# A change to a kernel

A Trainium2 kernel in Tile. Each change is traced through the code before it is run; then its result is given, and at the end why.

## The inputs

From the reference program:

~~~python
kernel_name = 'mk_xattn_seq_d2_seqx_r4_f62b4f'
~~~

The reference program's inputs, by name, type and shape:

~~~text
x: float32 [8, 256, 512]
ctx_2048: float32 [8, 256, 512]
mask_1x1xSxS2_fc1: float32 [1, 1, 256, 256]
mask_Bx1xSxS2_ff1: float32 [8, 1, 256, 256]
L0_xattn_ln1_s: float32 [512]
L0_xattn_ln1_b: float32 [512]
L0_xattn_w_qkv: float32 [512, 1536]
L0_xattn_b_qkv: float32 [1536]
L0_xattn_w_ao: float32 [512, 512]
L0_xattn_b_ao: float32 [512]
L0_xattn_ln2_s: float32 [512]
L0_xattn_ln2_b: float32 [512]
L0_xattn_w_q: float32 [512, 512]
L0_xattn_b_q: float32 [512]
L0_xattn_w_kv: float32 [512, 1024]
L0_xattn_b_kv: float32 [1024]
L0_xattn_w_co: float32 [512, 512]
L0_xattn_b_co: float32 [512]
L0_xattn_ln3_s: float32 [512]
L0_xattn_ln3_b: float32 [512]
L0_xattn_w1: float32 [512, 2048]
L0_xattn_b1: float32 [2048]
L0_xattn_w2: float32 [2048, 512]
L0_xattn_b2: float32 [512]
L1_xattn_ln1_w: float32 [512]
L1_xattn_ln1_b: float32 [512]
L1_xattn_ln2_w: float32 [512]
L1_xattn_ln2_b: float32 [512]
L1_xattn_maa_x: float32 [512]
L1_xattn_maa_w1: float32 [512, 160]
L1_xattn_maa_w2: float32 [5, 32, 512]
L1_xattn_maa_stack: float32 [1, 5, 512]
L1_xattn_time_decay: float32 [512]
L1_xattn_td_w1: float32 [512, 64]
L1_xattn_td_w2: float32 [64, 512]
L1_xattn_u: float32 [32, 16, 1]
L1_xattn_Wr: float32 [512, 512]
L1_xattn_Wk: float32 [512, 512]
L1_xattn_Wv: float32 [512, 512]
L1_xattn_Wg: float32 [512, 512]
L1_xattn_Wo: float32 [512, 512]
L1_xattn_gn_w: float32 [512]
L1_xattn_gn_b: float32 [512]
L1_xattn_ffn_maa_k: float32 [512]
L1_xattn_ffn_maa_r: float32 [512]
L1_xattn_Wfk: float32 [512, 512]
L1_xattn_Wfr: float32 [512, 512]
L1_xattn_Wfv: float32 [512, 512]
~~~

## The kernel

This version passes the check below. Parts that the changes do not touch are left out, as marked.

~~~python
from contextlib import ExitStack, nullcontext
import concourse.bass as bass
import concourse.tile as tile
from concourse import mybir
from concourse._compat import with_exitstack
F32 = mybir.dt.float32
F32R = mybir.dt.float32r
AF = mybir.ActivationFunctionType
ALU = mybir.AluOpType
AX = mybir.AxisListType
PSUM = bass.MemoryType.PSUM
DRAM = bass.MemoryType.DRAM
I32 = mybir.dt.int32
P = 128
D = 512
KC = 4
T = 256
EPS = 1e-5
CV = {}
_at = 0
for _n, _w in (
    ("ln1s", 4), ("ln1b", 4), ("bqkv", 12), ("ln2s", 4), ("ln2b", 4), ("bq", 4), ("bkv", 8),
    ("ln3s", 4), ("ln3b", 4), ("b1", 16), ("n1w", 4), ("n1b", 4), ("n2w", 4), ("n2b", 4),
    ("maax", 4), ("stack", 20), ("fmk", 4), ("fmr", 4), ("gnw", 4), ("gnb", 4),
):
    CV[_n] = (_at, _w)
    _at += _w
NCV = _at
RV = {n: i for i, n in enumerate(("bao", "bco", "b2", "td"))}
def slots(text):
    r = {}
    for item in text.split():
        name, at = item.split(":")
        r[name] = []
        for part in at.split(","):
            lo, _, hi = part.partition("-")
            r[name] += [f"{lo[0]}{i}" for i in range(int(lo[1:]), int((hi or lo)[1:]) + 1)]
    return r
SLOTS = {
    "attn": slots(
        "x:a0,a1 xr:a2 y:a3 u:a4-a7 s:a8-a11 v:a12,a13 ch:a14 cl:a15 stk:a16-a21 "
        "w:a16-a23 w1:d1,d3 e:b0-b3 pt:a22-a25 rb:b9 mc:d0,d1 mn:d2,d3 row:b8 sums:c0 mx:c1 rs_:c2 rsp:c3 cp:c4,c6"
    ),
    "mlp": slots("w:a8-a11 x:a0,a1 xr:a2 y:a3 u:a4-a7 hf:a12,a13 hid:a16-a23 row:b8"),
    "time": slots(
        "w:a24,a25 x:a0 xs:a4-a7 y:a3 s:a8-a11 m2h:d0 m2g:a14,a15 n:b0,b1 d2:b9 m1:d1 xn:d2 xa:d3,a13 xb:d5 "
        "in:a16-a19 ob:a12 vm:a20,a21 r0t:a22 sts:a23 on_:a2 "
        "ks:b2,b3 X:a24,a25 A:a1 sq:b8 cm:c2 gr:c3 dts:c6 s0t:c7"
    ),
    "chan": slots(
        "w:a6,a7 yn:a0,d1 g:d3 x4:a14 x5:a15 s:a8-a11,a3,a13 xs:a4,a5 kk:a6,a7 rr:b0,b1 kf:d0,d2"
    ),
}
SEQ = (
    "a0 b0 a1 e0 c0 b1 a2 e1 c1 d0 b2 a3 e2 c2 d1 b3 a4 e3 c3 d2 b4 a5 e4 c4 d3 b5 a6 e5 c5 d4 b6 a7 e6 c6 b7 "
    "e7 p0 o0 p1 t0 o1 d5 c7 p2 k0 r0 t1 v0 o2 p3 k1 r1 d6 t2 v1 o3 p4 k2 r2 t3 v2 o4 p5 k3 r3 d7 "
    "t4 v3 o5 p6 k4 r4 t5 v4 o6 p7 k5 r5 t6 v5 o7 k6 r6 t7 v6 k7 r7 v7"
)
BANKS = {
    "attn": slots("mm:k0,k1 sc:k2,k3 tr:k4,k5 cx:k6,k7"),
    "mlp": slots("tp:k4,k5 o:k0-k3 out:k6,k7"),
    "time": slots("tp:k2,k3 o:k0,k1 lo:k4 wtp:k5 up:k6,k7"),
    "chan": slots("tp:k2,k4 o:k5 o2:k1,k3,k0"),
}
AT = {
    "a": -0.5, "b": -8.75, "e": 1.8, "c": -9.5, "d": -9.3,
    "t": 6.5, "v": 7.65, "o": 5.8, "p": 4.9, "k": 7.05, "r": 7.2,
}
PACE = 1000
def r32(ap):
    return ap.bitcast(F32)
@with_exitstack
def block_kernel(ctx: ExitStack, tc: tile.TileContext, a: dict, out: bass.AP):
    nc = tc.nc
    NB = out.shape[0]
    V, S, G, TE = nc.vector, nc.scalar, nc.gpsimd, nc.tensor
    const = ctx.enter_context(tc.tile_pool(name="const", bufs=1))
    dram = ctx.enter_context(tc.tile_pool(name="dram", bufs=1, space=DRAM))
    wpool = ctx.enter_context(tc.tile_pool(name="w", bufs=4))
    wst = ctx.enter_context(tc.tile_pool(name="wst", bufs=2))
    wk = ctx.enter_context(tc.tile_pool(name="wk", bufs=1))
    psp = ctx.enter_context(tc.tile_pool(name="ps", bufs=1, space=PSUM))
    w = wst.tile([P, D], F32, name="w")
    nc.sync.dma_start(out=w[:, 0:P], in_=a["ident"])
    identr = const.tile([P, P], F32R, name="ident")
    V.tensor_copy(identr, w[:, 0:P])
    ident = r32(identr)
    cv = const.tile([P, NCV], F32, name="cv")
    nc.sync.dma_start(out=cv, in_=a["cvec"])
    pm = const.tile([P, 4], F32, name="pm")
    nc.sync.dma_start(out=pm, in_=a["pmask"])
    hl = const.tile([P, 2], F32, name="hl")
    nc.sync.dma_start(out=hl, in_=a["hilo"])
    pick = const.tile([8, P], F32R, name="pick")
    w = wst.tile([P, D], F32, name="w")
    nc.sync.dma_start(out=w[0:8, 0:P], in_=a["pick"])
    V.tensor_copy(pick, w[0:8, 0:P])
    nhalf = const.tile([P, 2], F32, name="nhalf")
    G.memset(nhalf, -0.5)
    def c(name, i):
        at, _ = CV[name]
        return cv[:, at + i : at + i + 1]
    phase, turn = [""], {}
    def wt(name, shape, dt=F32):
        tag = name
        if name in SLOTS[phase[0]]:
            tags = SLOTS[phase[0]][name]
            i = turn.get((phase[0], name), 0)
            turn[phase[0], name] = i + 1
            tag = tags[i % len(tags)]
        return wk.tile(shape, dt, name=name, tag=tag)
    def bank(kind, shape):
        kind = {"attn": {"tp": "mm", "o": "mm", "out": "mm"}, "time": {"mp": "tp"}}.get(phase[0], {}).get(kind, kind)
        tags = BANKS[phase[0]][kind]
        i = turn.get((phase[0], kind, "bank"), 0)
        turn[phase[0], kind, "bank"] = i + 1
        return psp.tile(shape, F32, name=kind, tag=tags[i % len(tags)])
    def load_row(name, tag="row"):
        t = wt(tag, [P, D])
        nc.sync.dma_start(out=t, in_=a["rvec"][RV[name] : RV[name] + 1, :].broadcast_to([P, D]))
        return t
    def centred(w, n, m=None):
        m = wt("cm", [P, n]) if m is None else m
        w3 = w.rearrange("p (h j) -> p h j", j=16)
        V.tensor_reduce(m, w3, AX.X, ALU.add)
        V.scalar_tensor_tensor(w3, m.unsqueeze(2).broadcast_to([P, n, 16]), -1.0 / 16.0, w3, ALU.mult, ALU.add)
    def load_unit(src, tag="w", centre=False, heads=False):
        hi, lo = wpool.tile([P, KC, D], F32R, name="whi"), wpool.tile([P, KC, D], F32R, name="wlo")
        n = 2 if SLOTS[phase[0]][tag][0][0] == "a" else 1
        for k in range(0, KC, n):
            w = wt(tag, [P, n, D])
            if heads:
                for i in range(4):
                    nc.sync.dma_start(out=w[32 * i : 32 * i + 32, 0, :], in_=src[P * i + 32 * k : P * i + 32 * k + 32, :])
            else:
                nc.sync.dma_start(out=w, in_=src[k * P : (k + n) * P, :].rearrange("(k p) d -> p k d", p=P))
            if centre:
                centred(w.rearrange("p k d -> p (k d)"), n * 32)
            S.copy(hi[:, k : k + n, :], w)
            V.tensor_tensor(lo[:, k : k + n, :], w, r32(hi[:, k : k + n, :]), ALU.subtract)
        return hi, lo
    def by_heads(name, i):
        t = wt("cp", [P, KC])
        for hm in range(4):
            for hc in range(4):
                nc.sync.dma_start(out=t[32 * hc : 32 * hc + 32, hm : hm + 1], in_=c(name, i + hc)[32 * hm : 32 * hm + 32, :])
        return t
    latest = [None]
    def mm3(o, ah, al, bh, bl, first, last):
        TE.matmul(o, ah, bh, start=first, stop=False)
        TE.matmul(o, ah, bl, start=False, stop=False)
        latest[0] = TE.matmul(o, al, bh, start=False, stop=last)
    def layernorm(x, xn=None, act=False):
        st = wt("st", [P, 2, 6])
        mv = wt("mv", [P, 2, 2])
        for t in range(2):
            V.bn_stats(st[:, t, :], x[:, t, :])
            V.bn_aggr(mv[:, t, :], st[:, t, :])
        rstd = wt("rstd", [P, 2])
        G.tensor_scalar(rstd, mv[:, :, 1], EPS, None, ALU.add)
        G.tensor_tensor(rstd, rstd, nhalf, ALU.pow)
        xn = x if xn is None else xn
        if act:
            nm = wt("nm", [P, 2])
            S.activation(nm, mv[:, :, 0], AF.Copy, scale=-1.0)
            for t in range(2):
                S.activation(nm[:, t : t + 1], nm[:, t : t + 1], AF.Copy, scale=rstd[:, t : t + 1])
                S.activation(xn[:, t, :], x[:, t, :], AF.Identity, bias=nm[:, t : t + 1], scale=rstd[:, t : t + 1])
            return xn
        for t in range(2):
            V.tensor_scalar(xn[:, t, :], x[:, t, :], mv[:, t, 0:1], rstd[:, t : t + 1], ALU.subtract, ALU.mult)
        return xn
    def to_t(xn, emit, kind="tp", behind=nullcontext):
        for k2 in range(2):
            tp = bank(kind, [P, 2, T])
            for kk in range(2):
                for t in range(2):
                    with behind():
                        latest[0] = TE.transpose(tp[:, kk, t * P : (t + 1) * P], xn[t][:, (2 * k2 + kk) * P : (2 * k2 + kk + 1) * P], ident)
            emit(k2, tp)
    def both(x):
        return [x[:, t, :] for t in range(2)]
    def split(y, eng=None, tag="s"):
        hi = wt(tag, [P, KC, T], F32R)
        lo = wt(tag, [P, KC, T], F32R)
        S.copy(hi, y)
        (eng or V).tensor_tensor(lo, y, r32(hi), ALU.subtract)
        return hi, lo
    def split_t(x, tag="s"):
        hi = wt(tag, [P, KC, T], F32R)
        lo = wt(tag, [P, KC, T], F32R)
        def emit(k2, tp):
            sl = slice(2 * k2, 2 * k2 + 2)
            S.copy(hi[:, sl, :], tp)
            V.tensor_tensor(lo[:, sl, :], tp, r32(hi[:, sl, :]), ALU.subtract)
        to_t(both(x), emit)
        return hi, lo
    def affine_t(xn, y, sname, bname):
        def emit(k2, tp):
            for kk in range(2):
                k = 2 * k2 + kk
                S.activation(y[:, k, :], tp[:, kk, :], AF.Identity, bias=c(bname, k), scale=c(sname, k))
        to_t(both(xn), emit)
        return y
    def ln_t(x, sname, bname):
        return split(affine_t(layernorm(x), wt("y", [P, KC, T]), sname, bname), G, "u")
    def proj_t(w, xt, emit, kind="o", noc=4, pairs=False):
        (wh, wl), (xh, xl) = w, xt
        for o2 in range(noc // 2):
            o = bank(kind, [P, 2, T])
            for oo in range(2):
                oc = 2 * o2 + oo
                cs = slice(oc * P, (oc + 1) * P)
                for k in range(KC):
                    mm3(o[:, oo, :], wh[:, k, cs], wl[:, k, cs], xh[:, k, :], xl[:, k, :], k == 0, k == KC - 1)
                if not pairs:
                    emit(oc, o[:, oo, :])
            if pairs:
                emit(slice(2 * o2, 2 * o2 + 2), o)
    def proj_n(ws, xts, emit, kind="o"):
        for t in range(2):
            ts = slice(t * P, (t + 1) * P)
            o = bank(kind, [P, D])
            n = len(ws)
            for u in range(n):
                (wh, wl), (xh, xl) = ws[u], xts[u]
                for k in range(KC):
                    mm3(o, xh[:, k, ts], xl[:, k, ts], wh[:, k, :], wl[:, k, :], u == 0 and k == 0, u == n - 1 and k == KC - 1)
            emit(t, o)
    def tok(ap):
        return ap.rearrange("(t p) d -> p t d", p=P)
    def load_x(src, tag):
        x = wt(tag, [P, 2, D])
        nc.sync.dma_start(out=x, in_=tok(src))
        return x
    def add_row(x, r):
        for t in range(2):
            G.tensor_tensor(x[:, t, :], x[:, t, :], r, ALU.add)
    def residual_out(ws, xts, base, dst):
        proj_n(ws, xts, lambda t, o: V.tensor_tensor(base[:, t, :], o, base[:, t, :], ALU.add), "out")
        nc.sync.dma_start(out=tok(dst), in_=base)
    def dtile(name, shape):
        return dram.tile(shape, F32, name=name)
    def mask_terms(src):
        m = wst.tile([P, D], F32, name="w").rearrange("p (t k) -> p t k", t=2)
        nc.sync.dma_start(out=m, in_=src.rearrange("(t p) k -> p t k", p=P))
        mc = wt("mc", [P, 2, T])
        mn = wt("mn", [P, 2, T])
        G.tensor_scalar(mc, m, -1.0 / (32.0 ** 0.5), None, ALU.mult)
        G.tensor_scalar(mn, m, 1.0, -10000.0, ALU.subtract, ALU.mult)
        return mc, mn
    def qk_t(w, xt, bname, b0):
        hi = wt("s", [P, KC, T], F32R)
        lo = wt("s", [P, KC, T], F32R)
        def emit(oc, o):
            S.activation(hi[:, oc, :], o, AF.Identity, bias=c(bname, b0 + oc))
            V.scalar_tensor_tensor(lo[:, oc, :], o, c(bname, b0 + oc), r32(hi[:, oc, :]), ALU.add, ALU.subtract)
        proj_t(w, xt, emit)
        return hi, lo
    def v_n(w, xt):
        v = wt("v", [P, 2, D])
        proj_n([w], [xt], lambda t, o: S.copy(v[:, t, :], o))
        return v
    def stack(q, k):
        qs, ks = [], []
        for hm in range(4):
            for t, parts, got in ((q, (0, 0, 1, 1), qs), (k, (0, 1, 0, 1), ks)):
                d = wt("stk", [P, KC, T], F32R)
                for i, part in enumerate(parts):
                    nc.sync.dma_start(out=r32(d)[32 * i : 32 * i + 32], in_=r32(t[part])[32 * hm : 32 * hm + 32])
                got.append(d)
        return qs, ks
    def attend(qs, ks, v, mc, mn, cp):
        hi = wt("ch", [P, KC, T], F32R)
        lo = wt("cl", [P, KC, T], F32R)
        for h2 in range(2):
            cx = bank("cx", [P, 2, T])
# ... lines 278 to 302 left out
                def product(kk, hc):
                    h = 4 * hc + hm
                    return TE.matmul(cx[32 * hc : 32 * hc + 32, kk2, :], v[:, kk, 32 * h : 32 * h + 32], pts[hc][:, kk, :], start=kk == 0, stop=kk == 1)
# ... lines 306 to 335 left out
    x2 = [dtile(f"x2_{b}", [T, D]) for b in range(NB)]
    x2p = [dtile(f"x2p_{b}", [T, D]) for b in range(NB)]
    x3 = [dtile(f"x3_{b}", [T, D]) for b in range(NB)]
    x5 = [dtile(f"x5_{b}", [T, D]) for b in range(NB)]
    gt = [dtile(f"gt_{b}", [P, KC, T]) for b in range(NB)]
    yg = [dtile(f"yg_{b}", [T, D]) for b in range(NB)]
    W = {}
    class SelfAttention:
        slots = "attn"
        def a(self, b, _):
            x = load_x(a["x"][b], "x")
            if b == 0:
                for i, n in enumerate(("q", "k", "v")):
                    W[0, n] = load_unit(a["wqkv"][:, i * D : (i + 1) * D])
                W["mask"] = mask_terms(a["smask"][0, 0])
            return ln_t(x, "ln1s", "ln1b")
        def b(self, b, xt):
            q = qk_t(W[0, "q"], xt, "bqkv", 0)
            k = qk_t(W[0, "k"], xt, "bqkv", 4)
            s = stack(q, k)
            return s, v_n(W[0, "v"], xt)
        def c(self, b, got):
            if b == 0:
                W[0, "o"] = load_unit(a["wao"], "w1", heads=True)
                W[0, "cp"] = by_heads("bqkv", 8)
            s, v = got
            return attend(*s, v, *W["mask"], W[0, "cp"])
        def d(self, b, cx):
            if b == 0:
                W[0, "row"] = load_row("bao")
            x = load_x(a["x"][b], "xr")
            add_row(x, W[0, "row"])
            residual_out([W[0, "o"]], [cx], x, x1[b])
    class CrossAttention:
        slots = "attn"
        def a(self, b, _):
            if b == 0:
                W[1, "k"] = load_unit(a["wkv"][:, 0:D], "w1")
                W[1, "v"] = load_unit(a["wkv"][:, D : 2 * D], "w1")
                W[1, "q"] = load_unit(a["wq"], "w1")
            et = split_t(load_x(a["ctx"][b], "x"), "u")
            return et, ln_t(load_x(x1[b], "x"), "ln2s", "ln2b")
        def b(self, b, got):
            et, xt = got
            mask = mask_terms(a["cmask"][b, 0])
            k = qk_t(W[1, "k"], et, "bkv", 0)
            v = v_n(W[1, "v"], et)
            q = qk_t(W[1, "q"], xt, "bq", 0)
            return mask, stack(q, k), v
        def c(self, b, got):
            if b == 0:
                W[1, "o"] = load_unit(a["wco"], "w1", heads=True)
                W[1, "cp"] = by_heads("bkv", 4)
            mask, s, v = got
            return attend(*s, v, *mask, W[1, "cp"])
        def d(self, b, cx):
            if b == 0:
                W[1, "row"] = load_row("bco")
            x = load_x(x1[b], "xr")
            add_row(x, W[1, "row"])
            residual_out([W[1, "o"]], [cx], x, x2[b])
    class Mlp:
        slots = "mlp"
        def __init__(self, half):
            self.half = half
        def a(self, b, _):
            h0 = self.half * 1024
            if b == 0:
                self.w1 = [load_unit(a["w1"][:, h0 + u * D : h0 + (u + 1) * D]) for u in range(2)]
            return ln_t(load_x(x2[b], "x"), "ln3s", "ln3b")
        def b(self, b, xt):
            return xt
        def c(self, b, xt):
            h0 = self.half * 1024
            if b == 0:
                self.w2 = [load_unit(a["w2"][h0 + u * D : h0 + (u + 1) * D, :]) for u in range(2)]
            hs = []
            for u in range(2):
                hf = wt("hf", [P, KC, T])
                hh = wt("hid", [P, KC, T], F32R)
                hl = wt("hid", [P, KC, T], F32R)
                def emit(oc, o):
                    S.activation(hf[:, oc, :], o, AF.Gelu_apprx_tanh, bias=c("b1", self.half * 8 + u * 4 + oc))
                    V.tensor_copy(hh[:, oc, :], hf[:, oc, :])
                    V.tensor_tensor(hl[:, oc, :], hf[:, oc, :], r32(hh[:, oc, :]), ALU.subtract)
                proj_t(self.w1[u], xt, emit)
                hs.append((hh, hl))
            return hs
        def d(self, b, hs):
            x = load_x((x2p if self.half else x2)[b], "xr")
            if self.half == 0:
                if b == 0:
                    self.row = load_row("b2")
                add_row(x, self.row)
            residual_out(self.w2, hs, x, x2p[b] if self.half == 0 else x3[b])
    last = [None]
    def behind():
        return nullcontext() if last[0] is None else tc.issue_after(last[0].ins)
    def shifted(xc, st, b, sx):
        G.tensor_tensor(sx[:, :, 1:], xc[:, :, : T - 1], xc[:, :, 1:], ALU.subtract)
        G.tensor_tensor(sx[:, :, 0:1], st[:, :, b : b + 1], xc[:, :, 0:1], ALU.subtract)
        return sx
    def heads(ap):
        return ap.rearrange("p t (h j) -> p (t h) j", j=16)
    def to_dram(src, dst, t):
        nc.sync.dma_start(out=dst[:, t * P : (t + 1) * P, :].rearrange("e p d -> p e d"), in_=src.rearrange("p (e d) -> p e d", e=8))
    def staged(shape):
        return wst.tile(shape, F32, name="w")
    class TimeMix:
        slots = "time"
        def a(self, b, _):
            if b == 0:
                for n in "gkvr":
                    W[n] = load_unit(a["w" + n], centre=n == "v")
                W["st1"] = wt("st1", [P, KC, NB])
                nc.sync.dma_start(out=W["st1"], in_=a["st1"])
                self.weights()
                ones5 = wt("n", [P, 5, 32])
                G.memset(ones5, 0.0)
                G.memset(ones5[:, :, 0:2], 1.0)
                self.xn = wt("xn", [P, 5, 4, 32], F32R)
                S.copy(self.xn[:, :, 3, :], ones5)
            xc = affine_t(layernorm(load_x(x3[b], "x"), act=True), wt("xs", [P, KC, T]), "n1w", "n1b")
            sx = shifted(xc, W["st1"], b, wt("xs", [P, KC, T]))
            xn = self.xn
            xs_ = [wt("xa", [P, 4, T], F32R), wt("xb", [P, 1, T], F32R)]
            for t in range(2):
                ts = slice(t * P, (t + 1) * P)
                lo_ps = bank("lo", [P, 160])
                for k in range(KC):
                    TE.matmul(lo_ps, xc[:, k, ts], W["m1"][:, k, :], start=k == 0, stop=False)
                for k in range(KC):
                    TE.matmul(lo_ps, sx[:, k, ts], W["m1x"][:, k, :], start=False, stop=k == KC - 1)
                tf = lo_ps.rearrange("p (f j) -> p f j", f=5)
                S.activation(tf, tf, AF.Tanh)
                S.copy(xn[:, :, 0, :], tf)
                S.copy(xn[:, :, 1, :], tf)
                V.tensor_tensor(xn[:, :, 2, :], tf, r32(xn[:, :, 0, :]), ALU.subtract)
                for i, (f0, n) in enumerate(((0, 4), (4, 1))):
                    tp = bank("lo", [P, n, P])
                    for ff in range(n):
                        TE.transpose(tp[:, ff, :].bitcast(F32R), xn[:, f0 + ff].rearrange("p r j -> p (r j)"), identr)
                    S.copy(xs_[i][:, :, ts], tp)
            return xc, sx, xs_
        def weights(self):
            md = wt("m1", [P, KC, 384])
            W["m1"], W["m1x"], W["d1"] = md[:, :, 0:160], md[:, :, 160:320], md[:, :, 320:384]
            nc.sync.dma_start(out=W["m1"], in_=a["maa1"].rearrange("(k p) n -> p k n", p=P))
            nc.sync.dma_start(out=W["d1"], in_=a["td1"].rearrange("(k p) n -> p k n", p=P))
            for k in range(KC):
                V.tensor_scalar(W["m1x"][:, k, :], W["m1"][:, k, :], c("maax", k), None, ALU.mult)
            W["m2"] = []
            for g in range(3):
                w2 = wt(("m2h", "m2g", "m2g")[g], [P, (1, 2, 2)[g], D], F32R)
                for i in range((1, 2, 2)[g]):
                    f = (0, 1, 3)[g] + i
                    W["m2"].append(w2[:, i, :])
                    w = wst.tile([P, D], F32, name="w")
                    G.memset(w, 0.0)
                    for r in range(3):
                        nc.sync.dma_start(out=w[32 * r : 32 * r + 32, :], in_=a["maa2"][32 * f : 32 * f + 32, :])
                    for r in range(2):
                        nc.sync.dma_start(out=w[96 + r : 97 + r, :], in_=a["stackr"][f : f + 1, :])
                    S.copy(w2[:, i, :], w)
                    wl = wst.tile([P, D], F32, name="w")
                    V.tensor_tensor(wl, w, r32(w2[:, i, :]), ALU.subtract)
                    V.tensor_scalar(w2[:, i, :], r32(w2[:, i, :]), hl[:, 0:1], None, ALU.mult)
                    V.scalar_tensor_tensor(w2[:, i, :], wl, hl[:, 1:2], r32(w2[:, i, :]), ALU.mult, ALU.add)
            W["d2"] = wt("d2", [P, D])
            nc.sync.dma_start(out=W["d2"][0:64, :], in_=a["td2"])
            nc.sync.dma_start(out=W["d2"][64:65, :], in_=a["rvec"][RV["td"] : RV["td"] + 1, :])
            W["ubc"] = wt("ubc", [P, 64])
            nc.sync.dma_start(out=W["ubc"], in_=a["ubc"])
        def mixed(self, got, f, emit):
            xc, sx, xs_ = got
            for k2 in range(2):
                mp = bank("mp", [P, 2, T])
                for kk in range(2):
                    cs = slice((2 * k2 + kk) * P, (2 * k2 + kk + 1) * P)
                    TE.matmul(mp[:, kk, :], W["m2"][f][:, cs], xs_[f // 4][:, f % 4, :], start=True, stop=True)
                ks = slice(2 * k2, 2 * k2 + 2)
                V.tensor_tensor(mp, mp, sx[:, ks, :], ALU.mult)
                emit(ks, mp, xc[:, ks, :])
        def mixed_split(self, got, f):
            hi = wt("s", [P, KC, T], F32R)
            lo = wt("s", [P, KC, T], F32R)
            def emit(ks, mp, xc):
                V.tensor_tensor(mp, mp, xc, ALU.add)
                S.copy(hi[:, ks, :], mp)
                V.tensor_tensor(lo[:, ks, :], mp, r32(hi[:, ks, :]), ALU.subtract)
            self.mixed(got, f, emit)
            return hi, lo
        def project(self, got, f, name, b):
            dst = dtile(f"{name}_{b}", [8, T, 64])
            def emit(t, o):
                n = wt("n", [P, D])
                S.copy(n, o)
                to_dram(n, dst, t)
            proj_n([W[name]], [self.mixed_split(got, f)], emit)
            return dst
        def b(self, b, got):
            def emit_g(ks, o):
                th = wt("n", [P, 2, T])
                S.activation(th, o, AF.Tanh, scale=0.5)
                V.scalar_tensor_tensor(th, th, 1.0, o, ALU.add, ALU.mult)
                nc.sync.dma_start(out=gt[b][:, ks, :], in_=th)
            proj_t(W["g"], self.mixed_split(got, 4), emit_g, pairs=True)
            return got, self.project(got, 0, "k", b)
        def e(self, b, got):
# ... lines 545 to 565 left out
            return rd, kd, vd, wd
        def n_tile(self, src, t, name=None):
            n_ = wt(name, [P, D]) if name else staged([P, D])
            nc.sync.dma_start(out=n_.rearrange("p (e d) -> p e d", e=8), in_=src[:, t * P : (t + 1) * P, :].rearrange("e p d -> p e d"))
            return n_
        def c(self, b, got):
            rd, kd, vd, wd = got
            def from_dram(src):
                d_ = wt("in", [P, 16, 64])
                nc.sync.dma_start(out=d_, in_=src.rearrange("e (c t) d -> (e c) t d", t=16))
                return d_
# ... lines 577 to 582 left out
            A = wt("A", [P, 16, 16, 4])
            def part(t, s_, dims):
                return bass.AP(A.tensor, A.offset + 64 * t + 4 * s_, [A.ap[0], *dims])
            X = wt("X", [P, 1024])
# ... lines 587 to 590 left out
            for m in (1, 2, 4, 8):
                nb = 8 // m
                R, K, Wd = (z.rearrange("p (n u) d -> p n u d", n=nb) for z in (rb, kb, wb))
                if m < 4:
                    for i in range(m):
                        X = wt("X", [P, 1024])[:, 0:512]
# ... lines 597 to 603 left out
                else:
                    ni = 16 // m
                    for n in range(nb):
                        for i in range(0, m, ni):
                            t0, s0 = (2 * n + 1) * m + i, 2 * n * m
                            X = wt("X", [P, 1024])
# ... lines 610 to 622 left out
            for t in range(16):
                n = t + 1
                Y = wt("X", [P, 1024])[:, : 64 * n] if t else ob[:, 0, :]
# ... lines 626 to 631 left out
                if t:
                    V.tensor_reduce(ob[:, t, :], Y.rearrange("p (d s) -> p d s", s=n), AX.X, ALU.add)
            def back(src, name):
                dst = dtile(f"{name}_{b}", [8, T, 64])
                nc.sync.dma_start(out=dst.rearrange("e (c t) d -> (e c) t d", t=16), in_=src)
                return dst
# ... lines 638 to 640 left out
        def d(self, b, got):
# ... lines 642 to 654 left out
            ks = [self.n_tile(ksd, t, "ks") for t in range(2)]
# ... lines 656 to 690 left out
            for q in range(4):
# ... lines 692 to 701 left out
                for par in range(2):
                    V.scalar_tensor_tensor(ov, op.rearrange("p t g j c -> p (t g) j c")[:, :, :, par], pm[:, 2 + par : 3 + par], ov, ALU.mult, ALU.add)
            oh = heads(o)
            gn = bank("up", [P, 3, 64])
            for t in range(2):
                sq = wt("sq", [P, D])
                S.activation(sq, o[:, t, :], AF.Square)
                V.tensor_reduce(gn[:, 0, 32 * t : 32 * t + 32], sq.rearrange("p (h j) -> p h j", j=16), AX.X, ALU.add)
            r = rsqrt(gn)
            V.tensor_tensor(oh, oh, r.unsqueeze(2).broadcast_to([P, 64, 16]), ALU.mult)
            nc.sync.dma_start(out=tok(yg[b]), in_=o)
    def rsqrt(gn):
        h, v, y = (gn[:, i, :] for i in range(3))
        r = wt("gr", [P, 64])
        V.tensor_scalar(v, h, 1.0 / 16.0, EPS, ALU.mult, ALU.add)
        V.tensor_scalar(h, v, -0.5, None, ALU.mult)
        V.tensor_scalar(y.bitcast(I32), v.bitcast(I32), 1, None, ALU.logical_shift_right)
        V.tensor_scalar(r.bitcast(I32), y.bitcast(I32), -1.0, 1597463007.0, ALU.mult, ALU.add)
        for i in range(3):
            V.tensor_tensor(y, h, r, ALU.mult)
            V.tensor_tensor(y, y, r, ALU.mult)
            V.scalar_tensor_tensor(v if i == 2 else r, y, 1.5, r, ALU.add, ALU.mult)
        return v
    def in_turn(unit):
        with behind():
            unit()
        last[0] = latest[0]
    def scaled(tp, k2, nm):
        for kk in range(2):
            k = 2 * k2 + kk
            S.activation(tp[:, kk, :], tp[:, kk, :], AF.Identity, bias=c(nm + "b", k), scale=c(nm + "w", k))
        return slice(2 * k2, 2 * k2 + 2)
    def parts():
        return wt("s", [P, KC, T], F32R), wt("s", [P, KC, T], F32R)
    def split_ps(hl_, ks, ps):
        S.copy(hl_[0][:, ks, :], ps)
        V.tensor_tensor(hl_[1][:, ks, :], ps, r32(hl_[0][:, ks, :]), ALU.subtract)
    class ChannelMix:
        slots = "chan"
        def __init__(self):
            self.yt, self.xr, self.xk, self.rr, self.kk = ({} for _ in range(5))
        def p(self, b):
            if b == 0:
                for n in ("o", "fk", "fr", "fv"):
                    W[n] = load_unit(a["w" + n])
                W["st0"] = wt("st0", [P, KC, NB])
                nc.sync.dma_start(out=W["st0"], in_=a["st0"])
            yn = wt("yn", [P, 2, D])
            nc.sync.dma_start(out=yn, in_=tok(yg[b]))
            g = wt("g", [P, KC, T])
            nc.sync.dma_start(out=g, in_=gt[b])
            self.yt[b] = yt = parts()
            def gated(k2, tp):
                ks = scaled(tp, k2, "gn")
                V.scalar_tensor_tensor(tp, tp, 0.5, g[:, ks, :], ALU.mult, ALU.mult)
                split_ps(yt, ks, tp)
            to_t(both(yn), gated)
        def o(self, b):
            x4 = load_x(x3[b], "x4")
            in_turn(lambda: proj_n([W["o"]], [self.yt.pop(b)], lambda t, o: V.tensor_tensor(x4[:, t, :], o, x4[:, t, :], ALU.add), "o2"))
            self.yn = layernorm(x4, wt("yn", [P, 2, D]), act=True)
            nc.sync.dma_start(out=tok(x5[b]), in_=x4)
        def t(self, b):
            self.xr[b], self.xk[b] = xr, xk = parts(), parts()
            def mixes(k2, tp):
                ks = scaled(tp, k2, "n2")
                both_ = wt("xs", [P, 2, 2, T])
                xc, sx = both_[:, 0], both_[:, 1]
                S.copy(xc, tp)
                V.tensor_tensor(sx[:, :, 1:], tp[:, :, : T - 1], xc[:, :, 1:], ALU.subtract)
                V.tensor_tensor(sx[:, :, 0:1], W["st0"][:, ks, b : b + 1], tp[:, :, 0:1], ALU.subtract)
                for nm, y, hl_ in (("fmr", bank("o", [P, 2, T]), xr), ("fmk", tp, xk)):
                    for kk in range(2):
                        V.scalar_tensor_tensor(y[:, kk, :], sx[:, kk, :], c(nm, 2 * k2 + kk), tp[:, kk, :], ALU.mult, ALU.add)
                    split_ps(hl_, ks, y)
            in_turn(lambda: to_t(both(self.yn), mixes))
        def r(self, b):
            self.rr[b] = rr = [wt("rr", [P, D]) for t in range(2)]
            in_turn(lambda: proj_n([W["fr"]], [self.xr.pop(b)], lambda t, o: S.activation(rr[t], o, AF.Tanh, scale=0.5), "o2"))
        def k(self, b):
            kh = wt("kk", [P, KC, T], F32R)
            kl = wt("kk", [P, KC, T], F32R)
            self.kk[b] = kh, kl
            def emit3(ks, o):
                kf = wt("kf", [P, 2, T])
                S.activation(kf, o, AF.Relu)
                V.scalar_tensor_tensor(o, o, 0.0, kf, ALU.max, ALU.mult)
                S.copy(kh[:, ks, :], o)
                V.tensor_tensor(kl[:, ks, :], o, r32(kh[:, ks, :]), ALU.subtract)
            in_turn(lambda: proj_t(W["fk"], self.xk.pop(b), emit3, "o2", pairs=True))
        def v(self, b):
            rr, x4 = self.rr.pop(b), load_x(x5[b], "x5")
            def emit4(t, o):
                V.scalar_tensor_tensor(o, rr[t], 1.0, o, ALU.add, ALU.mult)
                V.scalar_tensor_tensor(x4[:, t, :], o, 0.5, x4[:, t, :], ALU.mult, ALU.add)
            in_turn(lambda: proj_n([W["fv"]], [self.kk.pop(b)], emit4, "o2"))
            nc.sync.dma_start(out=tok(out[b]), in_=x4)
    jobs = [(ph, b) for ph in (SelfAttention(), CrossAttention(), Mlp(0), Mlp(1)) for b in range(NB)]
    tm, cm = TimeMix(), ChannelMix()
    got = {}
    def run(ph, stage, b, key):
        phase[0] = ph.slots
        got[key] = getattr(ph, stage)(b, got.get(key))
    seq = SEQ.split()
    def mix(n):
        for _ in range(min(n, len(seq))):
            stage, b = seq[0][0], int(seq.pop(0)[1:])
            if not base:
                base.append(tc.cur_priority)
            with tc.high_priority(tc.cur_priority - base[0] - int(PACE * (b + AT[stage]))):
                if stage in "potrkv":
                    phase[0] = cm.slots
                    getattr(cm, stage)(b)
                else:
                    run(tm, stage, b, ("t", b))
    base = []
    for i in range(-2, len(jobs) + 1):
        for stage, j in (("c", i), ("d", i - 1), ("b", i + 1), ("a", i + 2)):
            if 0 <= j < len(jobs):
                ph, b = jobs[j]
                run(ph, stage, b, j)
        if i >= len(jobs) - 2:
            mix(1 + (i == len(jobs) - 1))
    mix(len(seq))
def _arrays(inp):
    import numpy as np
# ... lines 828 to 831 left out
    cvec = np.concatenate(
        [cols(v) for v in (
            l0("ln1_s"), l0("ln1_b"), l0("b_qkv"), l0("ln2_s"), l0("ln2_b"), l0("b_q"), l0("b_kv"),
            l0("ln3_s"), l0("ln3_b"), l0("b1"), l1("ln1_w"), l1("ln1_b"), l1("ln2_w"), l1("ln2_b"),
            l1("maa_x"), l1("maa_stack"), l1("ffn_maa_k"), l1("ffn_maa_r"), l1("gn_w"), l1("gn_b"),
        )], axis=1)
    rvec = np.stack([l0("b_ao"), l0("b_co"), l0("b2"), l1("time_decay")])
    p = np.arange(P)
    pmask = np.stack([(p // 16) % 2 == 0, (p // 16) % 2 == 1, (p // 16) % 2 == 0, (p // 16) % 2 == 1], 1).astype(np.float32)
    pick = (np.arange(8)[:, None] % 4 == p[None, :] // 32).astype(np.float32)
    bmask = (p[:, None] % 32 // 8 == np.arange(32)[None, :] // 8).astype(np.float32)
    hi = (p < 32) | ((p >= 64) & (p < 97))
    ctx = f["ctx_2048"]
    nb = ctx.shape[0]
    st = lambda i: ctx[:, i, :].reshape(nb, KC, P).transpose(2, 1, 0)
    r = {
        "x": f["x"], "ctx": ctx, "smask": f["mask_1x1xSxS2_fc1"], "cmask": f["mask_Bx1xSxS2_ff1"],
        "ident": np.eye(P, dtype=np.float32), "cvec": cvec, "rvec": rvec, "pmask": pmask, "pick": pick, "bmask": bmask, "hilo": np.stack([hi, ~hi], 1).astype(np.float32), "stackr": l1("maa_stack").reshape(5, D),
        "wqkv": l0("w_qkv"), "wao": l0("w_ao"), "wq": l0("w_q"), "wkv": l0("w_kv"), "wco": l0("w_co"),
        "w1": l0("w1"), "w2": l0("w2"),
# ... lines 852 to 857 left out
def kernel(**inputs):
# ... lines 859 to 863 left out
    args = {k: nc.dram_tensor(f"in_{k}", v.shape, mybir.dt.from_np(v.dtype), kind="ExternalInput").ap() for k, v in arrays.items()}
    shape = np.shape(inputs["x"])
    out = nc.dram_tensor("out_0", shape, F32, kind="ExternalOutput").ap()
# ... lines 867 to 871 left out
~~~

## The check

Each version is built for the chip and then run in the instruction-level simulator with its race detector on. The run must end, and the outputs must be finite and agree with the reference within bounds. A version can fail by a data race, a semaphore race, a deadlock, NaN or inf, wrong values, a read of memory that it has not written, or a refusal by the build. The simulator fills memory that was never written with NaN and refuses most reads of bytes that still belong to an earlier tile. Tile gives a tile its slot at its first write; tiles of one tag take their slots in the order in which the code first writes them, while other ready work may be reordered; a deadlock over slots is found when the kernel is built. The race detector takes semaphore waits and drains, with what follows from them, as order. Queue order serves between TensorE's matmuls and transposes, except in the row-tile case below; on another engine it does not order a compute instruction's write after an earlier compute instruction's read, whatever the distance. It also counts as data races, when nothing orders them, two engines on one PSUM bank and 32-partition quadrant, reads included; two matmuls from different row tiles of one tiling mode into one bank and quadrant; and two Pool instructions in which different Q7 cores both read or both write the same 16 partitions, the cores being counted from each operand's start partition. A wait on an engine's compute instruction covers its earlier compute instructions. Most reads of SBUF or PSUM bytes last written under another tensor's name are refused, padding included.

## Change 1, to the kernel above

~~~diff
--- before.py
+++ after.py
@@ -41,31 +41,36 @@
         "x:a0,a1 xr:a2 y:a3 u:a4-a7 s:a8-a11 v:a12,a13 ch:a14 cl:a15 stk:a16-a21 "
         "w:a16-a23 w1:d1,d3 e:b0-b3 pt:a22-a25 rb:b9 mc:d0,d1 mn:d2,d3 row:b8 sums:c0 mx:c1 rs_:c2 rsp:c3 cp:c4,c6"
     ),
-    "mlp": slots("w:a8-a11 x:a0,a1 xr:a2 y:a3 u:a4-a7 hf:a12,a13 hid:a16-a23 row:b8"),
+    "mlp": slots("w:a8-a11 x:a0,a1 xr:b2,b3 y:a3 u:a4-a7 hid:a16-a23 row:b8 ps:a24,a25 ph:a12,a13 pl:a14,a15"),
+    "mlp2": slots("x:a0 xr:b0,b1 y:a3 u:a4-a7 hid:a8-a11,a13,d3"),
     "time": slots(
         "w:a24,a25 x:a0 xs:a4-a7 y:a3 s:a8-a11 m2h:d0 m2g:a14,a15 n:b0,b1 d2:b9 m1:d1 xn:d2 xa:d3,a13 xb:d5 "
         "in:a16-a19 ob:a12 vm:a20,a21 r0t:a22 sts:a23 on_:a2 "
-        "ks:b2,b3 X:a24,a25 A:a1 sq:b8 cm:c2 gr:c3 dts:c6 s0t:c7"
+        "ks:b2,b3 X:a24,a25 A:a1 sq:b2,b3 cm:c2 gr:c3 dts:c6 s0t:c7"
     ),
     "chan": slots(
-        "w:a6,a7 yn:a0,d1 g:d3 x4:a14 x5:a15 s:a8-a11,a3,a13 xs:a4,a5 kk:a6,a7 rr:b0,b1 kf:d0,d2"
+        "yn:a0,d1 g:d3 x4:a14 x5:a15 s:a8-a11,a3,a13 xs:a4,a5 kk:a6,a7 rr:b0,b1 kf:d0,d2"
     ),
 }
 SEQ = (
-    "a0 b0 a1 e0 c0 b1 a2 e1 c1 d0 b2 a3 e2 c2 d1 b3 a4 e3 c3 d2 b4 a5 e4 c4 d3 b5 a6 e5 c5 d4 b6 a7 e6 c6 b7 "
-    "e7 p0 o0 p1 t0 o1 d5 c7 p2 k0 r0 t1 v0 o2 p3 k1 r1 d6 t2 v1 o3 p4 k2 r2 t3 v2 o4 p5 k3 r3 d7 "
-    "t4 v3 o5 p6 k4 r4 t5 v4 o6 p7 k5 r5 t6 v5 o7 k6 r6 t7 v6 k7 r7 v7"
+    "a0 b0 a1 e0 c0 b1 a2 e1 c1 d0 b2 a3 e2 c2 d1 b3 e3 f4 f5 h4 c3 d2 f6 h5 f7 h6 i4 h7 i5 j4 i6 j5 d3 i7 j6 a4 j7 b4 a5 e4 c4 b5 "
+    "a6 e5 c5 d4 b6 a7 e6 c6 d5 b7 e7 p0 o0 p1 t0 o1 p2 k0 r0 t1 v0 o2 c7 p3 k1 r1 t2 v1 o3 p4 k2 r2 d6 t3 v2 o4 p5 k3 r3 "
+    "t4 v3 o5 p6 k4 r4 d7 t5 v4 o6 p7 k5 r5 t6 v5 o7 k6 r6 t7 v6 k7 r7 v7"
 )
+FIRST = 4
 BANKS = {
     "attn": slots("mm:k0,k1 sc:k2,k3 tr:k4,k5 cx:k6,k7"),
     "mlp": slots("tp:k4,k5 o:k0-k3 out:k6,k7"),
+    "mlp2": slots("tp:k4 o:k0-k3"),
     "time": slots("tp:k2,k3 o:k0,k1 lo:k4 wtp:k5 up:k6,k7"),
     "chan": slots("tp:k2,k4 o:k5 o2:k1,k3,k0"),
 }
 AT = {
     "a": -0.5, "b": -8.75, "e": 1.8, "c": -9.5, "d": -9.3,
-    "t": 6.5, "v": 7.65, "o": 5.8, "p": 4.9, "k": 7.05, "r": 7.2,
+    "f": 2.0, "h": 4.2, "i": 6.0, "j": 8.2,
+    "t": 16.5, "v": 17.65, "o": 15.8, "p": 14.9, "k": 17.05, "r": 17.2,
 }
+LATER = {"a": 10, "b": 10, "e": 10}
 PACE = 1000
 def r32(ap):
     return ap.bitcast(F32)
@@ -110,7 +115,7 @@
             tag = tags[i % len(tags)]
         return wk.tile(shape, dt, name=name, tag=tag)
     def bank(kind, shape):
-        kind = {"attn": {"tp": "mm", "o": "mm", "out": "mm"}, "time": {"mp": "tp"}}.get(phase[0], {}).get(kind, kind)
+        kind = {"attn": {"tp": "mm", "o": "mm", "out": "mm"}, "mlp2": {"out": "o"}, "time": {"mp": "tp"}}.get(phase[0], {}).get(kind, kind)
         tags = BANKS[phase[0]][kind]
         i = turn.get((phase[0], kind, "bank"), 0)
         turn[phase[0], kind, "bank"] = i + 1
@@ -124,8 +129,25 @@
         w3 = w.rearrange("p (h j) -> p h j", j=16)
         V.tensor_reduce(m, w3, AX.X, ALU.add)
         V.scalar_tensor_tensor(w3, m.unsqueeze(2).broadcast_to([P, n, 16]), -1.0 / 16.0, w3, ALU.mult, ALU.add)
-    def load_unit(src, tag="w", centre=False, heads=False):
+    kept = {}
+    def keep(name, k, n, hi, lo):
+        if name not in kept:
+            kept[name] = dtile(f"{name}_hi", [P, KC, D]), dtile(f"{name}_lo", [P, KC, D])
+        for dst, part in zip(kept[name], (hi, lo)):
+            nc.sync.dma_start(out=dst[:, k : k + n, :], in_=r32(part))
+    def split_ahead(name, src, k):
+        w, hi, lo = wt("ps", [P, 2, D]), wt("ph", [P, 2, D], F32R), wt("pl", [P, 2, D], F32R)
+        nc.sync.dma_start(out=w, in_=src[k * P : (k + 2) * P, :].rearrange("(k p) d -> p k d", p=P))
+        S.copy(hi, w)
+        V.tensor_tensor(lo, w, r32(hi), ALU.subtract)
+        keep(name, k, 2, hi, lo)
+    def load_unit(src, tag="w", centre=False, heads=False, name=None):
         hi, lo = wpool.tile([P, KC, D], F32R, name="whi"), wpool.tile([P, KC, D], F32R, name="wlo")
+        if name in kept:
+            for k in range(0, KC, 2):
+                for part, src_ in zip((hi, lo), kept[name]):
+                    nc.sync.dma_start(out=r32(part[:, k : k + 2, :]), in_=src_[:, k : k + 2, :])
+            return hi, lo
         n = 2 if SLOTS[phase[0]][tag][0][0] == "a" else 1
         for k in range(0, KC, n):
             w = wt(tag, [P, n, D])
@@ -138,6 +160,8 @@
                 centred(w.rearrange("p k d -> p (k d)"), n * 32)
             S.copy(hi[:, k : k + n, :], w)
             V.tensor_tensor(lo[:, k : k + n, :], w, r32(hi[:, k : k + n, :]), ALU.subtract)
+            if name:
+                keep(name, k, n, hi[:, k : k + n, :], lo[:, k : k + n, :])
         return hi, lo
     def by_heads(name, i):
         t = wt("cp", [P, KC])
@@ -145,6 +169,8 @@
             for hc in range(4):
                 nc.sync.dma_start(out=t[32 * hc : 32 * hc + 32, hm : hm + 1], in_=c(name, i + hc)[32 * hm : 32 * hm + 32, :])
         return t
+    def dtile(name, shape):
+        return dram.tile(shape, F32, name=name)
     latest = [None]
     def mm3(o, ah, al, bh, bl, first, last):
         TE.matmul(o, ah, bh, start=first, stop=False)
@@ -186,6 +212,9 @@
         S.copy(hi, y)
         (eng or V).tensor_tensor(lo, y, r32(hi), ALU.subtract)
         return hi, lo
+    def split_ps(hl_, ks, ps):
+        S.copy(hl_[0][:, ks, :], ps)
+        V.tensor_tensor(hl_[1][:, ks, :], ps, r32(hl_[0][:, ks, :]), ALU.subtract)
     def split_t(x, tag="s"):
         hi = wt(tag, [P, KC, T], F32R)
         lo = wt(tag, [P, KC, T], F32R)
@@ -202,8 +231,8 @@
                 S.activation(y[:, k, :], tp[:, kk, :], AF.Identity, bias=c(bname, k), scale=c(sname, k))
         to_t(both(xn), emit)
         return y
-    def ln_t(x, sname, bname):
-        return split(affine_t(layernorm(x), wt("y", [P, KC, T]), sname, bname), G, "u")
+    def ln_t(x, sname, bname, act=False):
+        return split(affine_t(layernorm(x, act=act), wt("y", [P, KC, T]), sname, bname), G, "u")
     def proj_t(w, xt, emit, kind="o", noc=4, pairs=False):
         (wh, wl), (xh, xl) = w, xt
         for o2 in range(noc // 2):
@@ -239,8 +268,6 @@
     def residual_out(ws, xts, base, dst):
         proj_n(ws, xts, lambda t, o: V.tensor_tensor(base[:, t, :], o, base[:, t, :], ALU.add), "out")
         nc.sync.dma_start(out=tok(dst), in_=base)
-    def dtile(name, shape):
-        return dram.tile(shape, F32, name=name)
     def mask_terms(src):
         m = wst.tile([P, D], F32, name="w").rearrange("p (t k) -> p t k", t=2)
         nc.sync.dma_start(out=m, in_=src.rearrange("(t p) k -> p t k", p=P))
@@ -395,39 +422,51 @@
             add_row(x, W[1, "row"])
             residual_out([W[1, "o"]], [cx], x, x2[b])
     class Mlp:
-        slots = "mlp"
-        def __init__(self, half):
-            self.half = half
+        def __init__(self, half, first):
+            self.half, self.first = half, first
+            self.slots = "mlp2" if first else "mlp"
         def a(self, b, _):
             h0 = self.half * 1024
-            if b == 0:
-                self.w1 = [load_unit(a["w1"][:, h0 + u * D : h0 + (u + 1) * D]) for u in range(2)]
-            return ln_t(load_x(x2[b], "x"), "ln3s", "ln3b")
+            if b == self.first:
+                self.w1 = [load_unit(a["w1"][:, h0 + u * D : h0 + (u + 1) * D], name=f"w1_{self.half}{u}") for u in range(2)]
+            return ln_t(load_x(x2[b], "x"), "ln3s", "ln3b", act=self.first > 0)
         def b(self, b, xt):
             return xt
         def c(self, b, xt):
             h0 = self.half * 1024
-            if b == 0:
-                self.w2 = [load_unit(a["w2"][h0 + u * D : h0 + (u + 1) * D, :]) for u in range(2)]
+            if b == self.first:
+                self.w2 = [load_unit(a["w2"][h0 + u * D : h0 + (u + 1) * D, :], name=f"w2_{self.half}{u}") for u in range(2)]
+            if b < FIRST - 1:
+                ahead = [(n, k) for n in ("o", "fk", "fr", "fv") for k in (0, 2)]
+                at = 3 * self.half + b
+                for n, k in ahead[8 * at // 6 : 8 * (at + 1) // 6]:
+                    split_ahead("w" + n, a["w" + n], k)
             hs = []
             for u in range(2):
-                hf = wt("hf", [P, KC, T])
                 hh = wt("hid", [P, KC, T], F32R)
                 hl = wt("hid", [P, KC, T], F32R)
-                def emit(oc, o):
-                    S.activation(hf[:, oc, :], o, AF.Gelu_apprx_tanh, bias=c("b1", self.half * 8 + u * 4 + oc))
-                    V.tensor_copy(hh[:, oc, :], hf[:, oc, :])
-                    V.tensor_tensor(hl[:, oc, :], hf[:, oc, :], r32(hh[:, oc, :]), ALU.subtract)
-                proj_t(self.w1[u], xt, emit)
+                def emit(ks, o):
+                    for oo in range(2):
+                        S.activation(o[:, oo, :], o[:, oo, :], AF.Gelu_apprx_tanh, bias=c("b1", self.half * 8 + u * 4 + ks.start + oo))
+                    split_ps((hh, hl), ks, o)
+                proj_t(self.w1[u], xt, emit, pairs=True)
                 hs.append((hh, hl))
             return hs
         def d(self, b, hs):
-            x = load_x((x2p if self.half else x2)[b], "xr")
-            if self.half == 0:
-                if b == 0:
-                    self.row = load_row("b2")
-                add_row(x, self.row)
-            residual_out(self.w2, hs, x, x2p[b] if self.half == 0 else x3[b])
+            if self.half == 0 and b == 0:
+                W["row"] = load_row("b2")
+            src, dst = (x2p, x3) if self.half else (x2, x2p)
+            def emit(t, o):
+                ts = slice(t * P, (t + 1) * P)
+                V.tensor_tensor(xr[t], o, xr[t], ALU.add)
+                nc.sync.dma_start(out=dst[b][ts, :], in_=xr[t])
+            xr = []
+            for t in range(2):
+                xr.append(wt("xr", [P, D]))
+                nc.sync.dma_start(out=xr[t], in_=src[b][t * P : (t + 1) * P, :])
+                if self.half == 0:
+                    G.tensor_tensor(xr[t], xr[t], W["row"], ALU.add)
+            proj_n(self.w2, hs, emit, "out")
     last = [None]
     def behind():
         return nullcontext() if last[0] is None else tc.issue_after(last[0].ins)
@@ -444,9 +483,13 @@
     class TimeMix:
         slots = "time"
         def a(self, b, _):
+            def load_four():
+                for n in "gkvr":
+                    W[n] = load_unit(a["w" + n], centre=n == "v", name="w" + n)
+            if b == FIRST:
+                load_four()
             if b == 0:
-                for n in "gkvr":
-                    W[n] = load_unit(a["w" + n], centre=n == "v")
+                load_four()
                 W["st1"] = wt("st1", [P, KC, NB])
                 nc.sync.dma_start(out=W["st1"], in_=a["st1"])
                 self.weights()
@@ -733,9 +776,6 @@
         return slice(2 * k2, 2 * k2 + 2)
     def parts():
         return wt("s", [P, KC, T], F32R), wt("s", [P, KC, T], F32R)
-    def split_ps(hl_, ks, ps):
-        S.copy(hl_[0][:, ks, :], ps)
-        V.tensor_tensor(hl_[1][:, ks, :], ps, r32(hl_[0][:, ks, :]), ALU.subtract)
     class ChannelMix:
         slots = "chan"
         def __init__(self):
@@ -743,7 +783,7 @@
         def p(self, b):
             if b == 0:
                 for n in ("o", "fk", "fr", "fv"):
-                    W[n] = load_unit(a["w" + n])
+                    W[n] = load_unit(a["w" + n], name="w" + n)
                 W["st0"] = wt("st0", [P, KC, NB])
                 nc.sync.dma_start(out=W["st0"], in_=a["st0"])
             yn = wt("yn", [P, 2, D])
@@ -796,7 +836,8 @@
                 V.scalar_tensor_tensor(x4[:, t, :], o, 0.5, x4[:, t, :], ALU.mult, ALU.add)
             in_turn(lambda: proj_n([W["fv"]], [self.kk.pop(b)], emit4, "o2"))
             nc.sync.dma_start(out=tok(out[b]), in_=x4)
-    jobs = [(ph, b) for ph in (SelfAttention(), CrossAttention(), Mlp(0), Mlp(1)) for b in range(NB)]
+    ml = [[Mlp(half, first) for half in range(2)] for first in (0, FIRST)]
+    jobs = [(ph, b) for ph in (SelfAttention(), CrossAttention()) for b in range(NB)] + [(ph, b) for ph in ml[0] for b in range(FIRST)]
     tm, cm = TimeMix(), ChannelMix()
     got = {}
     def run(ph, stage, b, key):
@@ -808,10 +849,15 @@
             stage, b = seq[0][0], int(seq.pop(0)[1:])
             if not base:
                 base.append(tc.cur_priority)
-            with tc.high_priority(tc.cur_priority - base[0] - int(PACE * (b + AT[stage]))):
+            at = b + AT[stage] + (LATER.get(stage, 0) if b >= FIRST else 0)
+            with tc.high_priority(tc.cur_priority - base[0] - int(PACE * at)):
                 if stage in "potrkv":
                     phase[0] = cm.slots
                     getattr(cm, stage)(b)
+                elif stage in "fhij":
+                    ph = ml[1][stage in "ij"]
+                    for st in "a" if stage in "fi" else "cd":
+                        run(ph, st, b, (stage in "ij", b))
                 else:
                     run(tm, stage, b, ("t", b))
     base = []
~~~

### Trace

1. Hunks in order.
- SLOTS: mlp `xr` moves to b2,b3; new `ps:a24,a25 ph:a12,a13 pl:a14,a15`; new phase `mlp2` (x:a0, xr:b0,b1, y:a3, u:a4-a7, hid:a8-a11,a13,d3); time `sq` moves from b8 to b2,b3; chan loses `w`.
- SEQ: stages f,h,i,j for batches 4-7 sit between e3 and a4; `FIRST = 4`; mlp2 banks tp:k4, o:k0-k3; new priorities.
- `bank`: mlp2 `out` maps to `o`.
- `keep`, `split_ahead`, cached branch of `load_unit`: DRAM tiles `{name}_hi/_lo`, reloaded into `whi`/`wlo`.
- `dtile` and `split_ps` move earlier; `ln_t` gains `act`.
- Mlp: Gelu in place in PSUM, `pairs=True`; `xr` becomes two [P,D] tiles; `W["row"]` lives on.
- TimeMix.a reloads g,k,v,r at b==4; ChannelMix.p loads named units.
- jobs: early Mlp for b 0-3, late Mlp through `mix`.

2. Is every name in `kept` complete before its reload? For half 0, b=0,1,2 give `at`=0,1,2 and slices 0:1, 1:2, 2:4. For half 1, `at`=3,4,5 give 4:5, 5:6, 6:8. All eight (n,k) pairs are written. Late batches fail `b < FIRST - 1`. So `wo, wfk, wfr, wfv` are whole long before p0, and the cached branch returns before `SLOTS[phase[0]][tag]`, where chan and mlp2 lack `w`. Names w1_00…w2_11 are kept by the early jobs; f4, h4, i4, j4 ask for the same. wg, wk, wv, wr are kept at a0 after `centred`, so the reload at a4 holds the centred `wv`. TimeMix's "wk" collides with no attention unit, as those pass no name.

3. Shapes and operands. `keep` copies `r32(part)` [P,n,D] to an F32 DRAM slice; the reload writes `r32(part[:, k:k+2, :])` from F32. Neither side casts, so the sync queue is legal; `stack` already feeds matmuls from F32R tiles filled through `r32(d)`, and the `hi` bytes were rounded by `S.copy(hi, w)`. Tags a12-a15, a24, a25 receive [P,2,D], 4 KiB, the size they already had. b0-b3 receive [P,D], 2 KiB. d3 receives [P,KC,T], 4 KiB, as chan `g` did. No tag is new, so SBUF does not grow. The in-place Gelu writes fp32 to PSUM; `split_ps` reads one PSUM input on VectorE. Bias index: half*8+u*4+ks.start+oo, at most 8+4+2+1=15, inside b1's 16 columns.

4. Seeding question for in-place PSUM. Each `o[:, oo, :]` group starts with `start=first` at k==0. With `pairs=True`, oo=0 finishes its accumulation before oo=1 starts, and both finish before `emit`. Clearing bits leaves oo=0's data, and no matmul follows the ScalarE write into that tile. ScalarE and VectorE on one bank are serialised by Tile within the tile.

5. Weight slots (`wpool`, bufs=4, one unit per slot pair). Allocation order: a0 four units; f4 two; h4 two; i4 two; j4 two; a4 four; p0 four.
- f4, h4 need g,k,v,r released; last readers b3 and e3 are traced before f4.
- i4 needs w1 half 0 released, last read in h7. SEQ traces "i4 h7", so does h7 need anything i4 holds? h7 reads `u` of f7. Rotation: f4 a4,a5; f5 a6,a7; f6 a4,a5; f7 a6,a7; i4 a4,a5 (reader of f6's is h6, earlier); i5 a6,a7 (after h7). i4's x, y, u are released without w1. h7 loads no unit. No cycle.
- j4 needs w2 half 0, last read h7's d stage, traced earlier.
- a4 follows j6 and precedes j7. Unit g takes a slot only after j7 finishes with w1 or w2. a4's own work does not read g,k,v,r; it writes x:a0, xs, xa, xb.

6. Does a4 take tags that j7 still needs? Count time `xs`: two per a stage over a4-a7: a0 a4,a5; a1 a6,a7; a2 a4,a5; a3 a6,a7; a4 a4,a5. mlp2 `u`: i6 a4,a5 (read by j6, before a4); i7 a6,a7 (read by j7). So a4's xc, sx land on a4,a5 and leave i7's tiles alone. a5 takes a6,a7 after j7. Time `xa`: a0 d3, a1 a13, a2 d3, a3 a13, a4 d3. mlp2 `hid` has six tags, four per stage: h4 0-3, h5 4,5,0,1, h6 2-5, h7 0-3, j4 4,5,0,1, j5 2-5, j6 0-3, j7 4,5,0,1. j7 therefore uses a13, d3, a8, a9.

7. Follow d3. Write order on tag d3 (bufs=1): j5's lo tile, then a4's `xa`, then j7's `hl` for u=0. a4's `xs_[0]` is first written in a4 by `S.copy(xs_[i][:, :, ts], tp)`. It is read by `mixed` through `xs_[f // 4][:, f % 4, :]` for f<4: b4 calls `self.project(got, 0, "k", b)`, f=0, which reads `xs_[0]`. b4 is traced after j7. So j7's `hl` on d3 waits for the release of `xa`, which needs b4's and e4's `mixed` reads.

8. Can b4 and e4 finish reading `xa` without j7? b4 first runs `mixed_split(got, 4)` into `s` tiles. Time `s` rotation over a8-a11: b takes four per batch (g, k); e's lines are left out, but `got` is passed on by b, and r, v are projected there. Tags a8, a9 in order: j7's u=1 tiles (a8, a9) are traced before b4's. If the `s` turn is a multiple of 4 at b4, the f=4 split goes to a8,a9 and f=0 to a10,a11; otherwise the reverse.
- The matmuls of f=0 read `xa` and write bank `mp` (k2,k3); two k2 trips take both banks, so the reads of `xa` need only banks. Bank k2/k3 order: j7's tiles on k0-k3 come first. j7 takes six `o` tiles: c four (u=0 two, u=1 two), d two. Turn before j7: seven stages × 6 = 42, 42 mod 4 = 2. So u=0 gets k2,k3, u=1 k0,k1, d k2,k3.
- j7's first tile on k2 is released only after `split_ps`'s VectorE subtract, which writes `hl` on d3.
- b4's `mp` tiles on k2,k3 are written in code order after j7's tiles on those tags.

9. The cycle. j7's `V.tensor_tensor(hl_[1][:, ks, :], ps, ...)` needs slot d3. d3 is held by a4's `xa` until b4's matmul reads it. That matmul needs a k2 or k3 slot, which j7's u=0 tiles hold until the same subtract runs. Counts rechecked: hid turn before j7 is 7×4=28, 28 mod 6 = 4: hh→a13, hl→d3. The tags list is a8,a9,a10,a11,a13,d3, index 5 = d3. `xa` turn at a4 is 4, 4 mod 2 = 0 → d3, provided only TimeMix.a calls `wt("xa")`; the printed lines show one call. h and j each run both "cd", and ml[1][0], ml[1][1] share the ("mlp2","hid") counter.

10. Could j7's `hl` write d3 before `xa` does? First writes of one tag follow code order, and a4 precedes j7. Is a4's `xa` write blocked? It needs bank k4 and a0, both freed by i7, and k2, k3, a4 and a5, freed by j6, so `xa` takes d3 and keeps it. The order is fixed on every schedule.

11. Remaining places. `sq` on b2,b3 follows `ks` within d; whether `ks` is read after `sq` lies in omitted lines, though `sq` comes after the output is formed. `W["row"]` on b8 lives to h7; time no longer uses b8. c3's and d2's tags (a16-a25, a12, a1, a2, b2, b3, and the small ones c3, c6, c7) avoid mlp2's.

12. Weighing. Names, shapes and space close. The d3 sequence a4 → j7 → b4, with banks k2/k3, forms a slot cycle independent of schedule, and such a deadlock is found at build. A miscount in the rotation is the main way it would pass; both counts were redone. The forecast is a deadlock.

Verdict before the run: it deadlocks (chance of passing: 14 in 100).

### Result

The version deadlocked.

~~~text
DeadlockException: Deadlock detected!
Tile x4_19492 (needed by I-19493, InstDMACopy from kernel.py::263) is waiting for a slot of tag 'a14' of pool 'wk' (bufs=1); all of that tag's slots are held by m2g_11646.
Tile s0t_18822 (needed by I-18823, InstDMACopy from kernel.py::696) is waiting for a slot of tag 'c7' of pool 'wk' (bufs=1); all of that tag's slots are held by s0t_18001.
Tile dts_18819 (needed by I-18820, InstMemset from kernel.py::693) is waiting for a slot of tag 'c6' of pool 'wk' (bufs=1); all of that tag's slots are held by dts_17998.
Tile x_17668 (needed by I-17669, InstDMACopy from kernel.py::263) is waiting for a slot of tag 'a0' of pool 'wk' (bufs=1); all of that tag's slots are held by x_17222.
Tile hid_16922 (needed by I-16951, InstTensorTensor from kernel.py::217) is waiting for a slot of tag 'd3' of pool 'wk' (bufs=1); all of that tag's slots are held by xa_16875.
Tile o_17045 (needed by I-17046, InstMatmult from kernel.py::176) is waiting for a slot of tag 'k2' of pool 'ps' (bufs=1); all of that tag's slots are held by o_16923.
Tile o_17072 (needed by I-17073, InstMatmult from kernel.py::176) is waiting for a slot of tag 'k3' of pool 'ps' (bufs=1); all of that tag's slots are held by o_16952.
Tile whi_16828 (needed by I-16830, InstDMACopy from kernel.py::149) is waiting for a slot of tag 'whi' (without tag= or offset=, a tile's tag is its name) of pool 'w' (bufs=4); all of that tag's slots are held by whi_15823, whi_15829, whi_16816, whi_16822.
Tile wlo_16829 (needed by I-16831, InstDMACopy from kernel.py::149) is waiting for a slot of tag 'wlo' (without tag= or offset=, a tile's tag is its name) of pool 'w' (bufs=4); all of that tag's slots are held by wlo_15824, wlo_15830, wlo_16817, wlo_16823.
If the tiles on a line above must be live at the same time, raise bufs= for their tag or give some of them another tag.
  line 913, in kernel: with tile.TileContext(nc, schedule_with_timeline_sim=True) as tc:
~~~

## Trying a fix

Step 9 found it: hid_16922 is j7's low part waiting for d3, held by a4's xa_16875, while o_16923 and o_16952 hold k2 and k3. SEQ's "a4 j7 b4" sets it off. Placing a4 after j7 gives d3 to j7 first and keeps every tag.

~~~diff
--- before.py
+++ after.py
@@ -54,5 +54,5 @@
 }
 SEQ = (
-    "a0 b0 a1 e0 c0 b1 a2 e1 c1 d0 b2 a3 e2 c2 d1 b3 e3 f4 f5 h4 c3 d2 f6 h5 f7 h6 i4 h7 i5 j4 i6 j5 d3 i7 j6 a4 j7 b4 a5 e4 c4 b5 "
+    "a0 b0 a1 e0 c0 b1 a2 e1 c1 d0 b2 a3 e2 c2 d1 b3 e3 f4 f5 h4 c3 d2 f6 h5 f7 h6 i4 h7 i5 j4 i6 j5 d3 i7 j6 j7 a4 b4 a5 e4 c4 b5 "
     "a6 e5 c5 d4 b6 a7 e6 c6 d5 b7 e7 p0 o0 p1 t0 o1 p2 k0 r0 t1 v0 o2 c7 p3 k1 r1 t2 v1 o3 p4 k2 r2 d6 t3 v2 o4 p5 k3 r3 "
     "t4 v3 o5 p6 k4 r4 d7 t5 v4 o6 p7 k5 r5 t6 v5 o7 k6 r6 t7 v6 k7 r7 v7"
~~~

No late Mlp stage now stands between a4 and the readers of its xa in b4 and e4. The rotations of hid, xs and the banks keep their turns, since each counter belongs to its phase, and no space is added. The message shows nothing stuck before a4. What remains is the later half of SEQ, where c7 and d6 now fall among channel stages with partly unseen lines, and a race the deadlock hid. A pass is likely. Chance of passing: 80 in 100.

The patched version passed the check.

The run confirms that tracing a4 after j7 removes the cycle; the patched version was not run on a chip. The patch cures the fault for the check and gives up the traced overlap of a4 with j7. `hid` and `xa` still share a13 and `d3`, so the cure rests on this order. That `e4` reads `xa` was a guess at left-out lines. The forecast's "now" is wrong: c7 and d6 do fall among channel stages, but they already did before the change, in "o1 d5 c7 p2" and "r1 d6 t2".

## Why change 1 failed

With `bufs=1`, tiles of one tag take the slot in the order in which the code first writes them, and each waits for the release of the one before. A stage placed between a tile's write and its last read must therefore not need that tag before it can give up something which the reader needs; here that is a PSUM bank. Before the change, `hid` ran on a16-a23, clear of the `xa` tags, and no Mlp stage came after a4.

On a chip. The build stops while the instructions are being ordered, so no program exists and nothing reaches a chip.

The trace in hindsight. Steps 6 to 10 decided it, and the message confirms the tags `d3`, `k2` and `k3`.

Step 1 is false in placing all of f, h, i, j between e3 and a4: j7 is traced after a4, as step 5 says, and that order makes the cycle. Step 5 is false in saying that i4's `u` is released without w1: j4's matmuls with w1 are its readers. This does no harm, since h7 reads `u` on a6,a7. Step 5 holds on unit g: j7's `c` matmuls free the two `w1` units, g and k take those slots, and v waits for a `w2` unit, which j7's `d` stage still has to read.

Steps 8 and 11 touched left-out lines of `e` and `d`. The patched version keeps `sq:b2,b3`, which settles that doubt for the check.

To carry over. When stages of two phases are interleaved and their tag lists share a `bufs=1` tag, count the rotation turns. Then check whether a stage traced between a tile's write and its last read has a tile on the same tag, and whether the pending reader needs a result of that stage, or a slot (a PSUM bank or an SBUF tag) that the stage frees only after it has written that tile.
